# A change to a kernel

A Trainium2 kernel in raw Bass. Each change is traced through the code before it is run; then its result is given, and at the end why.

## The inputs

The reference program's inputs, by name, type and shape:

~~~text
x: float32 [64, 128, 256]
ctx_1024: float32 [64, 128, 256]
L0_attn_in_proj_w: float32 [1288, 256]
L0_attn_conv_w: float32 [768, 1, 4]
L0_attn_conv_b: float32 [768]
L0_attn_norm_w: float32 [512]
L0_attn_out_proj_w: float32 [256, 512]
L0_attn_dt_bias: float32 [8]
L0_attn_A_log: float32 [8]
L0_attn_D_param: float32 [8]
L0_xattn_Wq: float32 [256, 256]
L0_xattn_bq: float32 [256]
L0_xattn_Wk: float32 [256, 256]
L0_xattn_bk: float32 [256]
L0_xattn_Wv: float32 [256, 256]
L0_xattn_bv: float32 [256]
L0_xattn_Wo: float32 [256, 256]
L0_xattn_bo: float32 [256]
L0_ffn_wf: float32 [256, 256]
L0_ffn_uf: float32 [256, 256]
L0_ffn_bf: float32 [256]
L0_ffn_wi: float32 [256, 256]
L0_ffn_ui: float32 [256, 256]
L0_ffn_bi: float32 [256]
L0_ffn_wc: float32 [256, 256]
L0_ffn_uc: float32 [256, 256]
L0_ffn_bc: float32 [256]
L0_ffn_wo: float32 [256, 256]
L0_ffn_uo: float32 [256, 256]
L0_ffn_bo: float32 [256]
L0_ffn_in_c: float32 [256]
L1_attn_w_q: float32 [256, 256]
L1_attn_w_k: float32 [256, 64]
L1_attn_w_v: float32 [256, 64]
L1_attn_w_o: float32 [256, 256]
L1_attn_g: float32 [256]
L1_xattn_Wq: float32 [256, 256]
L1_xattn_bq: float32 [256]
L1_xattn_Wk: float32 [256, 256]
L1_xattn_bk: float32 [256]
L1_xattn_Wv: float32 [256, 256]
L1_xattn_bv: float32 [256]
L1_ffn_gate_w: float32 [8, 256]
L1_ffn_lb_bias: float32 [8]
L1_ffn_expert_gate_w: float32 [8, 128, 256]
L1_ffn_expert_up_w: float32 [8, 128, 256]
L1_ffn_expert_down_w: float32 [8, 256, 128]
L1_ffn_shared_gate_w: float32 [256, 256]
L1_ffn_shared_up_w: float32 [256, 256]
L1_ffn_shared_down_w: float32 [256, 256]
~~~

## The kernel

This version passes the check below. Parts that the changes do not touch are left out, as marked.

~~~python
from contextlib import ExitStack, contextmanager
import numpy as np
import concourse.bass as bass
from concourse import mybir
P = 128
D = 256
DI = 512
NH = 8
HD = 64
CONV = 4
XBC = DI + 2 * P
HEADS = 16
DH = 16
KV = 4
E = 8
# ... lines 16 to 20 left out
I32 = mybir.dt.int32
# ... lines 22 to 27 left out
TOKENS = 64 * P
PAIRS = E * (E - 1) // 2
SLOTS = (TOKENS + PAIRS * (P - 1)) // P
BLANKS = 4 * -(-SLOTS // 4)
R_UP, R_SLOT, R_PAIR, R_STEP, R_TOK, R_END = np.cumsum([C_END, P, 1, PAIRS, 2 * PAIRS, TOKENS // P]).tolist()
ROW = 2 * D + 4
def constant_table():
# ... lines 35 to 54 left out
    pairs = np.array([(E - 1 - j, E - 1 - i) for j in range(E) for i in range(j)])
    t[:, R_STEP:R_STEP + 2 * (PAIRS - 1)] = (D * np.diff(pairs, axis=0)).T.reshape(-1)
    t[:, R_TOK:R_TOK + TOKENS // P] = np.arange(P)[:, None] + P * np.arange(TOKENS // P)[None, :]
# ... lines 58 to 63 stand in the diff
        p_chain p_stats p_min p_act p_nd p_cum p_cumT p_kept p_stored
    """.split(),
    "layer0": """
# ... lines 67 to 69 left out
        m_cur m_xn m_tr m_xnT m_xbc m_raw m_tap m_conv2 m_conv m_z m_ztanh m_zg m_xtanh m_xbcs
        m_xtr m_g m_xt m_xdt m_xd m_gm m_cum m_rel m_exp m_M m_y m_yx m_y2 m_ss m_seed m_rs
# ... lines 72 to 88 stand in the diff
        g_sum
    """.split(),
# ... lines 91 to 102 left out
def decoder(nc, args, xo_dram, cum_dram, table, out):
# ... lines 104 to 107 left out
     gate_w, lb_bias, e_gate, e_up, e_down, sh_gate, sh_up, sh_down) = args
    NB = x.shape[0]
    NT = NB * E
    with ExitStack() as stack:
        def sb(name, shape, dt=F32):
            return stack.enter_context(nc.sbuf_tensor(name, shape, dt))
        S = {name: stack.enter_context(nc.semaphore(name))
             for name in ["const_loaded"] + [f"x_loaded{c}" for c in range(8)]}
        @contextmanager
        def phase(name):
            own = {n: nc.alloc_semaphore(name=n) for n in SIGNALS[name]}
            S.update(own)
            with nc.Block() as block_:
                yield block_
            nc.clear_and_free_semaphores(list(own.values()))
            nc.all_engine_barrier()
        bank = [stack.enter_context(nc.psum_tensor(f"bank{k}", [P, 512], F32)) for k in range(8)]
# ... lines 125 to 146 left out
        def project32(pe, out_, act, w, blocks, n0, n1):
            for k in range(blocks):
                last = pe.matmul(out_, act[:, k, :], w[:, k, n0:n1], start=k == 0, stop=k == blocks - 1)
            return last
# ... lines 151 to 156 left out
        ident = const[:, C_ID:C_ID + P]
        upper = const[:, C_UP:C_UP + P]
# ... lines 159 to 165 left out
        small = sb("small", [P, 96])
        rows = sb("rows", [P, 4 * D])
        WORK, WORKR = 11664, 2560
        work = sb("work", [P, WORK])
# ... lines 170 to 174 left out
        def parts_view(region, base, k, n):
            return region[:, base:base + 2 * k * n].rearrange("p (s k n) -> p s k n", s=2, k=k)
        def plain_view(region, base, k, n):
            return region[:, base:base + k * n].rearrange("p (k n) -> p k n", k=k)
        d_state = sb("d_state", [P, 2, P])
# ... lines 180 to 182 left out
        w_gate = sb("w_gate", [P, 2, E])
        bvr = sb("bvr", [P, 2, 2], F32R)
        col = {}
        at = [0]
# ... lines 187 to 198 left out
        gcol = small_cols("gcol", 2)
        dbq = small_cols("dbq", 2)
        dbk = small_cols("dbk", 2)
        lbb = small_cols("lbb", E)
        bqk_row = rows[:, 0:2 * D]
        bo2_row = rows[:, 2 * D:3 * D]
        bo_row = rows[:, 3 * D:4 * D]
        wpos = [0]
        def wk(n):
            a = work[:, wpos[0]:wpos[0] + n]
            wpos[0] += n
            assert wpos[0] <= WORK, wpos
            return a
# ... lines 212 to 216 left out
            return a
        STAGES = 8
        def weights(pre, scratch, jobs):
            stages = [scratch[:, 512 * k:512 * k + 512] for k in range(STAGES)]
            def sync(e):
                for j, (rows_, n, _, _, _) in enumerate(jobs):
                    if past(j - STAGES + 1): e.wait_ge(S[pre + "_tr"], j - STAGES + 1)
                    e.dma_start(stages[j % STAGES][:, 0:n], rows_).then_inc(S[f"{pre}_load{j % STAGES}"], 16)
            def tensor(e, js=None):
                for j in js or range(len(jobs)):
                    _, n, _, _, sc = jobs[j]
                    scaled = sum(job[4] is not None for job in jobs[:j])
# ... lines 229 to 237 left out
            def scalar(e, js=None):
                for j in js or range(len(jobs)):
                    _, n, dst, f, _ = jobs[j]
                    e.wait_ge(S[pre + "_tr"], j + 1)
                    src = bank[j % 4][:, 0:n].rearrange("p (c r) -> p c r", r=P)
# ... lines 243 to 245 left out
            def vector(e, js=None):
                js = js or range(len(jobs))
                def scale(j):
                    if j < len(jobs) and jobs[j][4] is not None:
                        e.wait_ge(S[f"{pre}_load{j % STAGES}"], 16 * (j // STAGES + 1))
                        st = stages[j % STAGES][:, 0:jobs[j][1]]
                        e.tensor_tensor(st, st, jobs[j][4], ALU.mult).then_inc(S[pre + "_scaled"], 1)
                for j in list(js)[:2]:
                    scale(j)
                for j in js:
                    _, n, dst, f, _ = jobs[j]
                    e.wait_ge(S[pre + "_hi"], j + 1)
                    src = bank[j % 4][:, 0:n].rearrange("p (c r) -> p c r", r=P)
                    plain_, place = dst
                    if plain_:
                        e.tensor_scalar(place(1), src[:, 1:2], f, None, ALU.mult).then_inc(S[pre + "_lo"], 1)
                    else:
                        e.scalar_tensor_tensor(out=place(1), in0=src, scalar=f, in1=place(0).bitcast(F32),
                                               op0=ALU.mult, op1=ALU.subtract).then_inc(S[pre + "_lo"], 1)
                    if j + 2 in js: scale(j + 2)
            return sync, tensor, scalar, vector
        def to(view, r0):
            return False, lambda part: view[:, part, :, r0:r0 + P]
        def plain(view, r0):
            return True, lambda k: view[:, k:k + 1, r0:r0 + P]
# ... lines 271 to 294 left out
        def row_statistics(e, pre, b, src, cols, ready, factor=1.0, add=EPS):
            st, mv, x_, xh_, t_, y_ = cols
# ... lines 297 to 299 left out
            e.bn_stats(st, src).then_inc(S[pre + "_stats"], 1)
# ... lines 301 to 303 left out
            e.wait_ge(S[pre + "_aggr"], b + 1)
# ... lines 305 to 310 stand in the diff
        w_out = parts_view(w0r, 0, 4, D)
        w_cq = parts_view(w0r, 2048, 2, D)
        w_ckv = parts_view(w0r, 3072, 2, 2 * D)
# ... lines 314 to 321 left out
        jobs0 = [(in_proj[r * P:(r + 1) * P, :], D, plain(w_in, r * P), 1.0, None) for r in range(10)]
        for r in range(2):
            jobs0 += [(c_Wq[r * P:(r + 1) * P, :], D, to(w_cq, r * P), 1.0, None),
                      (c_Wk[r * P:(r + 1) * P, :], D, to(w_ckv, r * P), 1.0, None),
                      (c_Wv[r * P:(r + 1) * P, :], D, to(w_ckv, D + r * P), 1.0, None),
                      (c_Wo[r * P:(r + 1) * P, :], D, to(w_co, r * P), 1.0, None),
                      (wo[r * P:(r + 1) * P, :], D, plain(w_rxo, r * P), 1.0, None)]
# ... lines 329 to 334 stand in the diff
        bo2_in = work[:, 768:768 + D]
        CHUNK = max(1, NB // 8)
        stats0 = work[:, 1024:1024 + NB * 6].rearrange("p (b n) -> p b n", n=6)
# ... lines 338 to 350 stand in the diff
            first = p // 4 * CHUNK + p % 4
            return first, first + 4
        with phase("start") as block:
            @block.sync
            def _(e):
# ... lines 356 to 361 stand in the diff
                e.wait_ge(S["p_stored"], 16)
            @block.gpsimd
            def _(e):
                for c in range(NB // CHUNK):
                    e.dma_start(x_res[:, c * CHUNK * D:(c + 1) * CHUNK * D].rearrange("p (b d) -> p b d", d=D),
                                x[c * CHUNK:(c + 1) * CHUNK].rearrange("b t d -> t b d")).then_inc(S[f"x_loaded{c}"], 16)
                for dst, src in ((cw, conv_w.rearrange("(j p) o k -> p j (o k)", p=P)),
                                 (cb, conv_b.rearrange("(j p) -> p j", p=P)),
                                 (expA, A_log.partition_broadcast(P)), (dtb, dt_bias.partition_broadcast(P)),
                                 (dpar, D_param.partition_broadcast(P)),
                                 (gb[:, 0:2], bf.rearrange("(j p) -> p j", p=P)),
                                 (gb[:, 2:4], bi.rearrange("(j p) -> p j", p=P)),
                                 (gb[:, 4:6], bc.rearrange("(j p) -> p j", p=P)),
                                 (inc, in_c.rearrange("(j p) -> p j", p=P)),
                                 (bvc, c_bv.rearrange("(j p) -> p j", p=P)),
                                 (bqk_row[:, 0:D], c_bq.partition_broadcast(P)),
                                 (bqk_row[:, D:2 * D], c_bk.partition_broadcast(P)),
                                 (bo2_in, c_bo.partition_broadcast(P)), (bo_row, bo.partition_broadcast(P)),
                                 (nw_row, norm_w.partition_broadcast(P))):
                    with nc.allow_non_contiguous_dma(reason="small vectors, once"):
                        e.dma_start(dst, src).then_inc(S["small_loaded"], 16)
            @block.tensor
            def _(e):
# ... lines 385 to 413 left out
                for c in range(2):
                    last = e.matmul(small_bank[:, 0:NH], const[:, C_ONE:C_ONE + P], w_dt[:, c, :], start=c == 0, stop=c == 1)
                last.then_inc(S["q_sums"], 1)
                e.wait_ge(S["q_held"], 1)
# ... lines 418 to 424 stand in the diff
                    last = mm3(e, small_bank[:, D:2 * D], (bvr[:, 0, k:k + 1].to_broadcast([P, P]),
# ... lines 426 to 436 stand in the diff
                    e.wait_ge(S["q_tr"], p + 1)
                    if past(p - 3): e.wait_ge(S["q_dt"], p - 3)
                    e.activation(q_x[p % 4].rearrange("p t c i -> p (t c i)"), x_bank[p % 2][:, :], ACT.Copy)\
                        .then_inc(S["q_xT"], 1)
                for p in range(PAIRS_OF_X):
                    take(p)
# ... lines 443 to 455 stand in the diff
            def _(e):
# ... lines 457 to 509 left out
                e.wait_ge(S["bv_hi"], 1)
# ... lines 511 to 517 stand in the diff
                e.tensor_copy(tab3[:, :, 2 * NH:3 * NH], heads_of(dt))
# ... lines 519 to 524 stand in the diff
                e.tensor_copy(tab3[:, :, NH:2 * NH], heads_of(dt_bank[:, 0:NT]))
        wpos[0] = rpos[0] = 0
# ... lines 527 to 554 left out
        c_o_ = layer0_weights.enter_context(nc.sbuf_tensor("c_o_", [P, D], F32))[:, :]
# ... lines 556 to 561 stand in the diff
            two = len(pt_banks) == 2
# ... lines 563 to 601 left out
            def inverse(e, b):
# ... lines 603 to 606 left out
                e.tensor_copy(a_wide.rearrange("p (h d) -> p h d", d=DH),
                              a_ri.unsqueeze(2).to_broadcast([P, HEADS, DH])).then_inc(S[pre + "_rinv"], 1)
# ... lines 609 to 657 left out
        with phase("layer0") as block:
            @block.sync
            def _(e):
                def load_sums(b):
                    if past(b): e.wait_ge(S["m_y"], 2 * b)
                    if past(b): e.wait_ge(S["m_ss"], b)
                    src = cum_dram[b] if isinstance(b, int) else cum_dram[ds(b, 1)].rearrange("o n -> (o n)")
# ... lines 665 to 671 left out
                    e.dma_start(tile(xo_dram, b), r_xo_[:, :]).then_inc(S["r_store"], 16)
# ... lines 673 to 685 left out
            def _(e):
# ... lines 687 to 730 left out
                def c_transpose(b):
# ... lines 732 to 734 left out
                    for c in range(4):
                        src = (c_xn_ if c < 2 else c_ctx_)[:, (c % 2) * P:(c % 2) * P + P]
# ... lines 737 to 845 left out
            def _(e):
# ... lines 847 to 991 left out
            def _(e):
# ... lines 993 to 1035 left out
                def m_weights(b, half):
                    e.wait_ge(S["m_exp"], 2 * b + 1 + half)
                    part = m_E[:, 4 * half:4 * half + 4, :]
# ... lines 1039 to 1176 left out
                    if live(b):
                        r_update(b)
# ... lines 1179 to 1184 stand in the diff
                    e.wait_ge(S["m_cur"], b + 1)
                    if past(2 * b): e.wait_ge(S["m_y"], 2 * b)
                    e.tensor_tensor(m_xdt_.rearrange("p (h d) -> p h d", d=HD), x3,
                                    c_dt.unsqueeze(2).to_broadcast([P, NH, HD]), ALU.mult).then_inc(S["m_xdt"], 1)
                    e.wait_ge(S["m_xdt"], b + 1)
                    e.tensor_tensor(m_xD.rearrange("p (h d) -> p h d", d=HD), x3,
                                    dpar.unsqueeze(2).to_broadcast([P, NH, HD]), ALU.mult).then_inc(S["m_xd"], 1)
                def rotate(b):
# ... lines 1193 to 1195 left out
                    e.tensor_tensor(c_rot_.rearrange("p (h o d) -> p h o d", o=2, d=DH // 2),
                                    c_qk.rearrange("p (h o d) -> p h o d", o=2, d=DH // 2)[:, :, ::-1, :],
                                    const[:, C_SIN:C_SIN + DH].rearrange("p (o d) -> p o d", o=2).unsqueeze(1)
                                    .to_broadcast([P, 2 * HEADS, 2, DH // 2]), ALU.mult).then_inc(S["c_rot"], 1)
# ... lines 1200 to 1204 left out
                def step(i):
# ... lines 1206 to 1216 left out
                    b = i - 1
# ... lines 1218 to 1293 stand in the diff
        s_xn_ = wk(D)
        s_T = wr(2 * D).rearrange("p (s k t) -> p s k t", s=2, k=2)
        NR = D + 2 * KV * DH
# ... lines 1297 to 1315 left out
        g_T = wk(D)
# ... lines 1317 to 1328 stand in the diff
                def load_context(b):
                    if past(b): e.wait_ge(S["d_tr"], b)
                    e.dma_start(d_ctx_, tile(ctx, b)).then_inc(S["d_ctx"], 16)
                def step(i):
                    b = i
                    if live(b):
                        load_output(b)
                    b = i - 2
                    if live(b):
                        load_context(b)
# ... lines 1339 to 1344 stand in the diff
                    for c in range(2):
                        last = e.transpose(bank[0][:, c * P:c * P + P], s_xn_[:, c * P:c * P + P], ident)
                    last.then_inc(S["s_tr"], 1)
                def s_project(b):
                    e.wait_ge(S["s_lo"], b + 1)
                    project(e, bank[0][:, 0:NQ], s_T, w_sqkv, 2, 0, NQ).then_inc(S["s_qkv"], 1)
                def s_turn_qk(b):
                    e.wait_ge(S["s_qr"], 2 * b + 2)
                    e.wait_ge(S["s_v"], b + 1)
                    for c in range(3):
                        last = e.transpose(bank[0][:, c * P:c * P + P], s_qr_[:, c * P:c * P + P], ident)
                    last.then_inc(S["s_qtr"], 1)
                def s_out(b):
                    e.wait_ge(S["s_olo"], b + 1)
                    project(e, bank[1][:, D:2 * D], s_oT, w_so, 2, 0, D).then_inc(S["s_proj"], 1)
                def d_transpose(b):
# ... lines 1361 to 1364 left out
                    for c in range(4):
                        src = (d_xn_ if c < 2 else d_ctx_)[:, (c % 2) * P:(c % 2) * P + P]
                        last = e.transpose(bank[5][:, c * P:c * P + P], src, ident)
                    last.then_inc(S["d_tr"], 1)
                def d_project(b):
# ... lines 1370 to 1375 left out
                    project32(e, bank[6][:, 0:D], d_T[:, 2:4, :], w_dv, 2, 0, D).then_inc(S["d_vmm"], 1)
# ... lines 1377 to 1382 left out
                def d_turn(b):
                    e.wait_ge(S["d_exp"], b + 1)
                    e.transpose(bank[6][:, 0:P], d_P_, ident).then_inc(S["d_ptr"], 1)
# ... lines 1386 to 1461 left out
            def _(e):
# ... lines 1463 to 1546 left out
            def _(e):
                def lo(pre, b, dst, src, high):
                    e.wait_ge(S[pre + "hi"], b + 1)
                    e.tensor_tensor(dst, src, high.bitcast(F32), ALU.subtract).then_inc(S[pre + "lo"], 1)
# ... lines 1551 to 1554 left out
                def s_head(b):
                    e.wait_ge(S["s_xo"], 16 * (b + 1))
                    if past(b): e.wait_ge(S["s_x3"], b)
                    e.tensor_tensor(s_h_, s_xo_, v_row, ALU.add).then_inc(S["s_u"], 1)
                def s_join(b):
                    e.wait_ge(S["s_h"], b + 1)
                    e.tensor_tensor(x_res[:, ds(b * D, D)], s_h_, x_res[:, ds(b * D, D)], ALU.add).then_inc(S["s_x3"], 1)
# ... lines 1562 to 1567 left out
                def s_rotary(b):
                    e.wait_ge(S["s_qkv"], b + 1)
                    if past(b): e.wait_ge(S["s_qtr"], b)
                    rf = const[:, C_RF:C_RF + DH]
                    e.tensor_tensor(s_qr_[:, 0:D].rearrange("p (h d) -> p h d", d=DH),
                                    bank[0][:, 0:D].rearrange("p (h d) -> p h d", d=DH),
                                    rf.unsqueeze(1).to_broadcast([P, HEADS, DH]), ALU.mult).then_inc(S["s_qr"], 1)
# ... lines 1575 to 1579 left out
                    last.then_inc(S["s_qr"], 1)
                def s_residual(b):
                    e.wait_ge(S["s_proj"], b + 1)
                    e.wait_ge(S["s_xn"], b + 1)
# ... lines 1584 to 1602 left out
                def g_norm(b):
                    e.wait_ge(S["g_rs"], b + 1)
                    e.tensor_scalar(tab[:, ds(b * TAB + 3 * NH, 1)], g_cols[1][:, 0:1], 1.0, None, ALU.mult)
                    e.tensor_scalar(tab[:, ds(b * TAB + 3 * NH + 1, 1)], g_cols[5], 1.0, None, ALU.mult)
                    normed("g", b, g_xn_, x_res[:, ds(b * D, D)], g_cols, "g_tr", b)
                def g_logits(b):
# ... lines 1609 to 1614 stand in the diff
                        normed("s", b, s_xn_, x_res[:, ds(b * D, D)], s_cols, "s_tr", b)
# ... lines 1616 to 1667 left out
                        d_residual(b)
# ... lines 1669 to 1682 stand in the diff
                    e.wait_ge(S["d_xn"], b + 1)
                    e.tensor_tensor(x_res[:, ds(b * D, D)], x_res[:, ds(b * D, D)], dbv_row, ALU.add).then_inc(S["d_x4b"], 1)
                def step(i):
                    b = i - 13
                    if live(b):
                        newton("g", b, g_cols)
                    b = i - 11
                    if live(b):
                        newton("d", b, d_cols)
                        add_bias(b)
                    b = i - 8
# ... lines 1694 to 1710 stand in the diff
        wpos[0] = rpos[0] = 4096
        def by_tile(a):
            return a.rearrange("p (b e) -> p b e", e=E)
# ... lines 1714 to 1730 left out
        wpos[0] = WORK - 4 * NB
# ... lines 1732 to 1735 left out
        with phase("route") as block:
            @block.sync
            def _(e):
                e.dma_start(t_table, table[:, C_END:R_END]).then_inc(S["t_table"], 16)
                w2[0](e)
                e.wait_ge(S["w2_tr"], len(jobs2))
                w3[0](e)
            @block.tensor
            def _(e):
                w2[1](e)
                e.wait_ge(S["t_hot"], 1)
                for q in range(PAIRS):
                    last = e.matmul(bank[7][0:NB, SPARE + q:SPARE + q + 1], t_hot[:, :, q], const[:, C_ONE:C_ONE + 1],
                                    start=True, stop=True)
                last.then_inc(S["t_tiles"], 1)
                e.wait_ge(S["t_prefix"], 1)
                for g in range(4):
                    e.matmul(bank[4 + g][:, 0:SPARE], r_up, t_hot[:, 16 * g:16 * g + 16, :], start=True, stop=False)
                    e.matmul(bank[4 + g][:, 0:SPARE], const[0:NB, C_ONE:C_ONE + P], t_prod[0:NB, 16 * g:16 * g + 16, :],
                             start=False, stop=True)
                e.matmul(bank[4][:, SPARE:SPARE + PAIRS], const[0:NB, C_ONE:C_ONE + P], t_tiles[0:NB], start=True, stop=True)\
                    .then_inc(S["t_rank"], 1)
                e.wait_ge(S["w2_lo"], len(jobs2))
                w3[1](e)
                e.wait_ge(S["t_sums"], 1)
                e.matmul(bank[5][:, SPARE:SPARE + 2 * E], const[:, C_ONE:C_ONE + P], t_sums, start=True, stop=True)\
                    .then_inc(S["t_tot"], 1)
                e.wait_ge(S["t_owner"], 1)
                for c in range(2):
                    last = e.transpose(bank[6][0:1, c * P:c * P + SLOTS], t_owner[0:SLOTS, c:c + 1], ident[0:SLOTS, 0:SLOTS])
                last.then_inc(S["t_ownT"], 1)
            @block.scalar
            def _(e):
                e.activation(t_s, logits, ACT.Exp, scale=-1.0).then_inc(S["t_sig"], 1)
                w2[2](e)
                w3[2](e)
            @block.vector
            def _(e):
# ... lines 1774 to 1806 left out
                e.tensor_tensor(t_hot, t_id.unsqueeze(2).to_broadcast([P, NB, PAIRS]),
                                r_pair.unsqueeze(1).to_broadcast([P, NB, PAIRS]), ALU.is_equal).then_inc(S["t_hot"], 1)
# ... lines 1809 to 1811 left out
                e.tensor_tensor(t_prod[0:NB], r_up[0:NB, 0:NB].unsqueeze(2).to_broadcast([NB, NB, PAIRS]),
                                t_tiles[0:NB].unsqueeze(1).to_broadcast([NB, NB, PAIRS]), ALU.mult).then_inc(S["t_prefix"], 1)
# ... lines 1814 to 1821 left out
                for g in range(4):
                    of = slice(16 * g, 16 * g + 16)
# ... lines 1824 to 1841 left out
                e.tensor_reduce(t_sums[:, E:2 * E], t_mask.rearrange("p b e -> p e b"), AX.X, ALU.add).then_inc(S["t_sums"], 1)
# ... lines 1843 to 1856 left out
        wpos[0] = rpos[0] = 0
        f_row = wk(8 * ROW).rearrange("p (r d) -> p r d", r=8)
        k_row = f_row
        f_T = [wr(2 * D).rearrange("p (s k t) -> p s k t", s=2, k=2) for _ in range(2)]
        f_hT = [wr(2 * D).rearrange("p (s k t) -> p s k t", s=2, k=2) for _ in range(2)]
# ... lines 1862 to 1868 stand in the diff
            first = -(-(lag + ring) // ring) * ring
# ... lines 1870 to 1890 left out
        with phase("experts") as block:
            @block.sync
            def _(e):
                for r in range(RF):
                    e.wait_ge(S[f"f_put{r}"], 16 * (NB // RF))
                def load(i, r, turn):
                    if used(i, RK):
                        e.wait_ge(S[f"k_put{r}"], 16 * turn)
                        e.sem_inc(S["sp_passed"], 1)
                    src = slots.rearrange("(s p) d -> s p d", p=P)
                    src = src[i] if isinstance(i, int) else src[ds(i, 1)].rearrange("o p d -> p (o d)")
                    e.dma_start(k_row[:, r, :], src).then_inc(S[f"k_row{r}"], 16)
                rounds(e, SLOTS, RK, LK, lambda stage: stage(0, load))
                for r in range(RK):
                    e.wait_ge(S[f"k_put{r}"], 16 * len(range(r, SLOTS, RK)))
            @block.tensor
            def _(e):
                def transpose(i, r, turn):
                    q = r % 2
                    e.wait_ge(S["f_xn"], i + 1)
                    if used(i, 2): e.wait_ge(S["f_lo"], i - 1)
                    for c in range(2):
                        last = e.transpose(bank[6 + q][:, c * P:c * P + P], f_row[:, r, c * P:c * P + P], ident)
                    last.then_inc(S["f_tr"], 1)
# ... lines 1915 to 1926 left out
                def down(i, r, turn):
                    q = r % 2
                    e.wait_ge(S["f_hlo"], i + 1)
# ... lines 1930 to 1936 stand in the diff
                    stage(2, up)
# ... lines 1938 to 1961 left out
                def k_up(i, r, turn):
# ... lines 1963 to 1965 left out
                    for x_ in range(2):
                        of = ds(column[r, x_], 2 * P)
# ... lines 1968 to 1978 left out
                def k_down(i, r, turn):
                    q = r % 2
                    e.wait_ge(S["k_hlo"], i + 1)
                    if used(i, 2): e.wait_ge(S["k_y"], i - 1)
# ... lines 1983 to 1989 stand in the diff
                    stage(4, k_up)
# ... lines 1991 to 1994 left out
            def _(e):
# ... lines 1996 to 2042 left out
            def _(e):
                def norm(i, r, turn):
# ... lines 2045 to 2048 left out
                    src = where[:, i] if isinstance(i, int) else where[:, ds(i, 1)].rearrange("p o f -> p (o f)")
# ... lines 2050 to 2116 left out
            def _(e):
                last_slot, last_token = e.to_reg(SLOTS * P - 1), e.to_reg(TOKENS - 1)
                def scatter(i, r, turn):
                    e.wait_ge(S["f_x6"], i + 1)
                    e.sem_inc(S["pool_passed"], 1)
                    e.indirect_dma_start(slots, bass.IndirectOffsetOnAxis(f_row[:, r, 2 * D + 3:ROW].bitcast(I32), 0),
                                         f_row[:, r, :], None, bounds_check=last_slot).then_inc(S[f"f_put{r}"], 16)
                rounds(e, NB, RF, LF, lambda stage: stage(5, scatter))
                def spread(i, r, turn):
                    e.wait_ge(S["k_y"], i + 1)
                    e.sem_inc(S["pool_passed"], 1)
                    e.indirect_dma_start(tokens_out,
                                         bass.IndirectOffsetOnAxis(k_row[:, r, 2 * D + 2:2 * D + 3].bitcast(I32), 0),
                                         k_y_[:, r, :], None, bounds_check=last_token, oob_is_err=False).then_inc(S[f"k_put{r}"], 16)
                rounds(e, SLOTS, RK, LK, lambda stage: stage(7, spread))
# ... lines 2132 to 2142 left out
def kernel(**inputs):
# ... lines 2144 to 2148 left out
    for name in _INS:
        a = _np.ascontiguousarray(inputs[name])
        arrays[f"in_{name}"] = a
        args.append(nc.dram_tensor(f"in_{name}", a.shape, mybir.dt.from_np(a.dtype), kind="ExternalInput").ap())
# ... lines 2153 to 2160 left out
~~~

## The check

Each version is built for the chip and then run in the instruction-level simulator with its race detector on. The run must end, and the outputs must be finite and agree with the reference within bounds. A version can fail by a data race, a semaphore race, a deadlock, NaN or inf, wrong values, a read of memory that it has not written, or a refusal by the build. The simulator fills memory that was never written with NaN and refuses most reads of bytes that still belong to an earlier tile.

## Change 1, to the kernel above

~~~diff
--- before.py
+++ after.py
@@ -58,6 +58,7 @@
     return t
 SIGNALS = {
     "start": """
+        l1_small l1_wg l1_whi l1_wlo b_gate q_gate
         dt_loaded small_loaded halved bias_rows_ready bo2_mm start_state bv_hi bv_lo expA_ready
         w0_load0 w0_load1 w0_load2 w0_load3 w0_load4 w0_load5 w0_load6 w0_load7 w0_scaled w0_tr w0_hi w0_lo
         q_zero q_dtw q_wdt q_sums q_tr q_xT q_dt q_held q_dtT
@@ -72,17 +73,13 @@
         m_ytr m_yhi m_ylo m_out m_x1 c_stats c_aggr c_seed c_rs c_xn c_ctx c_x1b c_tr c_hi c_lo c_q
         c_kv c_kb c_qb c_v c_rot c_cos c_qr c_qtr c_kT c_qT c_sc c_max c_exp c_ptr c_pt c_pv
         c_rec c_rinv c_rtr c_rT c_o c_ohi c_olo c_proj c_x2 r_stats r_aggr r_seed r_rs r_xn r_tr r_xnT r_fi
-        r_tfi r_go r_tg r_xo r_store r_a r_b r_d
-    """.split(),
-    "between": """
-        w1_load0 w1_load1 w1_load2 w1_load3 w1_load4 w1_load5 w1_load6 w1_load7 w1_scaled w1_tr w1_hi w1_lo b_v b_vrow b_gate l1_small
-        l1_wg l1_whi l1_wlo
+        r_tfi r_go r_tg r_xo r_store r_a r_b r_d blank_ready blank
     """.split(),
     "layer1": """
         s_shift s_guess s_n1 s_n2 s_n3 s_n4 s_n5 s_n6 s_n7 s_n8 s_n9 s_n10 s_n11
         d_shift d_guess d_n1 d_n2 d_n3 d_n4 d_n5 d_n6 d_n7 d_n8 d_n9 d_n10 d_n11
         g_shift g_guess g_n1 g_n2 g_n3 g_n4 g_n5 g_n6 g_n7 g_n8 g_n9 g_n10 g_n11
-        blank_ready blank s_xo s_u s_h s_x3 s_stats s_aggr s_seed s_rs s_xn s_tr s_hi s_lo s_qkv s_qr s_v s_qtr s_kT
+        b_v b_vrow l1_bias s_xo s_u s_h s_x3 s_stats s_aggr s_seed s_rs s_xn s_tr s_hi s_lo s_qkv s_qr s_v s_qtr s_kT
         s_qT s_sc s_max s_exp s_ptr s_pt s_ptv s_pv s_rec s_rinv s_rtr s_rT s_o s_ohi s_olo s_proj s_x4
         d_stats d_aggr d_seed d_rs d_xn d_ctx d_x4b d_tr d_xcT d_qk d_vmm d_qk_sb d_v d_sc d_max
         d_nmax d_exp d_ptr d_pt d_pv d_rinv d_x5 g_stats g_aggr g_seed g_rs g_xn g_tr g_xnT g_lg
@@ -305,6 +302,15 @@
             if past(b): e.wait_ge(S[pre + "_rs"], b)
             e.tensor_scalar(x_, mv[:, 1:2], factor, add, ALU.mult, ALU.add).then_inc(S[pre + "_seed"], 1)
             rsqrt_seed(e, pre, b, x_, xh_, t_, y_)
+        w1p = sb("w1p", [P, 2048])
+        w_uo = plain_view(w1p, 0, 2, D)
+        w_dq = plain_view(w1p, 512, 2, D)
+        w_dk = plain_view(w1p, 1024, 2, D)
+        w_dv = plain_view(w1p, 1536, 2, D)
+        NQ = D + 2 * KV * DH
+        w_s = sb("w_s", [P, 4 * NQ + 4 * D], F32R)
+        w_sqkv = parts_view(w_s, 0, 2, NQ)
+        w_so = parts_view(w_s, 4 * NQ, 2, D)
         layer0_weights = ExitStack()
         w0r = layer0_weights.enter_context(nc.sbuf_tensor("w0r", [P, 6144], F32R))
         w0p = layer0_weights.enter_context(nc.sbuf_tensor("w0p", [P, 6144], F32))
@@ -329,6 +335,11 @@
             for g, (wx, wu) in enumerate(ff):
                 jobs0 += [(wx[r * P:(r + 1) * P, :], D, plain(w_rx, g * D + r * P), 1.0, None),
                           (wu[r * P:(r + 1) * P, :], D, plain(w_ru, g * D + r * P), 0.5, None)]
+        for r in range(2):
+            jobs0 += [(uo[r * P:(r + 1) * P, :], D, plain(w_uo, r * P), 0.5, None),
+                      (d_Wq[r * P:(r + 1) * P, :], D, plain(w_dq, r * P), 1.0, None),
+                      (d_Wk[r * P:(r + 1) * P, :], D, plain(w_dk, r * P), 1.0, None),
+                      (d_Wv[r * P:(r + 1) * P, :], D, plain(w_dv, r * P), 1.0, None)]
         jobs0 += [(out_proj[r * P:(r + 1) * P, :], DI, to(w_out, r * P), 1.0, nw_row) for r in range(2)]
         w0 = weights("w0", stage0, jobs0)
         dt_stage = work[0:NH, 512:512 + D]
@@ -338,13 +349,17 @@
         pn = work[:, 1408:1408 + 4 * NB].rearrange("p (k b) -> p k b", k=4)
         q_w = work[:, 1664:1664 + 8 * 32].rearrange("p (j c n) -> p j c n", j=4, c=2)
         q_x = [work[:, 6144 + 512 * k:6656 + 512 * k].rearrange("p (t c i) -> p t c i", t=2, c=2) for k in range(4)]
-        pdt = [work[:, 8192 + 512 * k:8704 + 512 * k] for k in range(4)]
+        pdt = [work[:, 6144 + 512 * k:6656 + 512 * k] for k in range(4)]
         cumT = work[:, 10240:10752]
         q_dtT = work[:, 10752:11264]
         mean_all, rstd_all = tab3[:, :, 3 * NH], tab3[:, :, 3 * NH + 1]
         dt_bank, turned_bank, small_bank = bank[4], bank[5], bank[7]
         x_bank = [bank[5], bank[6]]
         PAIRS_OF_X = NB // 2
+        LATE = len(jobs0) - 2
+        qkv_raw = work[:, 8192:8192 + 2 * NQ].rearrange("p (k n) -> p k n", k=2)
+        so_raw = work[:, 8192 + 2 * NQ:8192 + 2 * NQ + 2 * D].rearrange("p (k n) -> p k n", k=2)
+        gate_stage = work[0:E, 11264:11264 + D]
         def heads_of(a):
             return a.rearrange("p (b h) -> p b h", h=NH)
         def pair_of(p):
@@ -356,6 +371,17 @@
                 e.dma_start(const[:, :], table[:, 0:C_END]).then_inc(S["const_loaded"], 16)
                 e.dma_start(dt_stage, in_proj[DI + XBC:DI + XBC + NH, :]).then_inc(S["dt_loaded"], 16)
                 w0[0](e)
+                for dst, src in ((qkv_raw[:, :, 0:D], s_wq.rearrange("(k p) n -> p k n", p=P)),
+                                 (qkv_raw[:, :, D:D + KV * DH], s_wk.rearrange("(k p) n -> p k n", p=P)),
+                                 (qkv_raw[:, :, D + KV * DH:NQ], s_wv.rearrange("(k p) n -> p k n", p=P)),
+                                 (so_raw, s_wo.rearrange("(k p) n -> p k n", p=P)),
+                                 (gcol, s_g.rearrange("(j p) -> p j", p=P)),
+                                 (dbq, d_bq.rearrange("(j p) -> p j", p=P)),
+                                 (dbk, d_bk.rearrange("(j p) -> p j", p=P)),
+                                 (lbb, lb_bias.partition_broadcast(P)),
+                                 (gate_stage, gate_w)):
+                    with nc.allow_non_contiguous_dma(reason="small vectors, once"):
+                        e.dma_start(dst, src).then_inc(S["l1_small"], 16)
                 e.wait_ge(S["p_kept"], 1)
                 e.dma_start(cum_dram.rearrange("(k c) (h t) -> (c h) k t", k=NT // P, h=NH),
                             cumT.rearrange("p (k t) -> p k t", t=P)).then_inc(S["p_stored"], 16)
@@ -418,7 +444,17 @@
                 for q in range(4):
                     last = e.transpose(turned_bank[:, q * P:q * P + P], q_dtT[:, q * P:q * P + P], ident)
                 last.then_inc(S["q_dtT"], 1)
+                e.wait_ge(S["p_nd"], 1)
+                e.matmul(dt_bank[:, 0:NT], upper, pdt[3], start=True, stop=True).then_inc(S["p_cum"], 1)
+                for k in range(0, NT, P):
+                    last = e.matmul(bank[6][:, k:k + P], pdt[3][:, k:k + P], upper, start=True, stop=True)
+                last.then_inc(S["p_cumT"], 1)
                 w0[1](e, range(PAIRS_OF_X, len(jobs0)))
+                e.wait_ge(S["l1_small"], 9 * 16)
+                for c in range(2):
+                    last = e.transpose(small_bank[:, 2 * NH + c * E:2 * NH + c * E + E], gate_stage[:, c * P:c * P + P],
+                                       ident[0:E, 0:E])
+                last.then_inc(S["q_gate"], 1)
                 e.wait_ge(S["bv_lo"], 1)
                 e.wait_ge(S["w0_lo"], len(jobs0))
                 for k in range(2):
@@ -426,11 +462,6 @@
                                                            bvr[:, 1, k:k + 1].to_broadcast([P, P])),
                                (w_co[:, 0, k, :], w_co[:, 1, k, :]), k == 0, k == 1)
                 last.then_inc(S["bo2_mm"], 1)
-                e.wait_ge(S["p_nd"], 1)
-                e.matmul(dt_bank[:, 0:NT], upper, pdt[3], start=True, stop=True).then_inc(S["p_cum"], 1)
-                for k in range(0, NT, P):
-                    last = e.matmul(bank[6][:, k:k + P], pdt[3][:, k:k + P], upper, start=True, stop=True)
-                last.then_inc(S["p_cumT"], 1)
             @block.scalar
             def _(e):
                 def take(p):
@@ -443,13 +474,19 @@
                     w0[2](e, [p])
                 e.wait_ge(S["q_dt"], PAIRS_OF_X)
                 e.activation(q_dtT, dt_bank[:, :], ACT.Copy).then_inc(S["q_held"], 1)
-                w0[2](e, range(PAIRS_OF_X, len(jobs0)))
                 e.wait_ge(S["small_loaded"], 15 * 16)
                 e.activation(expA, expA, ACT.Exp).then_inc(S["expA_ready"], 1)
                 e.wait_ge(S["p_min"], 1)
                 e.activation(pdt[1], pdt[1], ACT.Exp).then_inc(S["p_chain"], 1)
                 e.wait_ge(S["p_chain"], 1)
                 e.activation(pdt[3], pdt[1], ACT.Ln, bias=const[:, C_ONE:C_ONE + 1]).then_inc(S["p_act"], 1)
+                w0[2](e, range(PAIRS_OF_X, len(jobs0)))
+                e.wait_ge(S["q_gate"], 1)
+                e.activation(w_gate[:, :, :], small_bank[:, 2 * NH:2 * NH + 2 * E].rearrange("p (k n) -> p k n", k=2),
+                             ACT.Copy).then_inc(S["b_gate"], 1)
+                e.wait_ge(S["l1_wg"], 1)
+                e.activation(w_sqkv[:, 0], qkv_raw, ACT.Copy).then_inc(S["l1_whi"], 1)
+                e.activation(w_so[:, 0], so_raw, ACT.Copy).then_inc(S["l1_whi"], 1)
                 e.wait_ge(S["p_cumT"], 1)
                 e.activation(cumT, bank[6][:, :], ACT.Copy).then_inc(S["p_kept"], 1)
             @block.vector
@@ -511,7 +548,12 @@
                 e.tensor_tensor(bvr[:, 1, :], bvc, bvr[:, 0, :].bitcast(F32), ALU.subtract).then_inc(S["bv_lo"], 1)
                 e.wait_ge(S["halved"], 2)
                 e.tensor_copy(d_state[:, :, :], inc.unsqueeze(2).to_broadcast([P, 2, P])).then_inc(S["start_state"], 1)
-                w0[3](e, range(PAIRS_OF_X, len(jobs0)))
+                e.wait_ge(S["l1_small"], 9 * 16)
+                for k in range(2):
+                    e.tensor_tensor(so_raw[:, k, k * P:k * P + P], so_raw[:, k, k * P:k * P + P], ident, ALU.add)
+                for k in range(2):
+                    last = e.tensor_scalar(qkv_raw[:, k, :], qkv_raw[:, k, :], gcol[:, k:k + 1], None, ALU.mult)
+                last.then_inc(S["l1_wg"], 1)
                 e.wait_ge(S["expA_ready"], 1)
                 e.wait_ge(S["p_act"], 1)
                 link(e.scalar_tensor_tensor(out=dt, in0=v, scalar=0.0, in1=nd, op0=ALU.max, op1=ALU.add))
@@ -519,6 +561,10 @@
                 link(e.tensor_tensor(heads_of(nd), heads_of(dt), expA.unsqueeze(1).to_broadcast([P, NB, NH]),
                                      ALU.mult))
                 e.tensor_copy(tab3[:, :, 0:NH], heads_of(nd)).then_inc(S["p_nd"], 1)
+                w0[3](e, range(PAIRS_OF_X, len(jobs0)))
+                e.wait_ge(S["l1_whi"], 2)
+                e.tensor_tensor(w_sqkv[:, 1], qkv_raw, w_sqkv[:, 0].bitcast(F32), ALU.subtract)
+                e.tensor_tensor(w_so[:, 1], so_raw, w_so[:, 0].bitcast(F32), ALU.subtract).then_inc(S["l1_wlo"], 1)
                 e.wait_ge(S["bo2_mm"], 1)
                 e.tensor_tensor(bo2_row, small_bank[:, D:2 * D], bo2_in, ALU.add).then_inc(S["bias_rows_ready"], 1)
                 e.wait_ge(S["p_cum"], 1)
@@ -556,6 +602,8 @@
         c_oT = wr(2 * D).rearrange("p (s k t) -> p s k t", s=2, k=2)
         r_xn_ = wk(D)
         r_T = wk(D).rearrange("p (k t) -> p k t", k=2)
+        slots = nc.dram_tensor("pair_rows", (BLANKS * P, ROW), F32, kind="Internal").ap()
+        blank = wk(D + 4)
         def head_cols(blk, odd, g):
             return blk * NH + 2 * g + odd
         def attention_stage(pre, qT, kT, vx, kv_of, Pb, PT, rT, sc_banks, pt_banks, o_bank, o_free):
@@ -1179,6 +1227,16 @@
                 pipeline(e, 5, step)
             @block.gpsimd
             def _(e):
+                e.memset(blank, 0.0).then_inc(S["blank_ready"], 1)
+                e.wait_ge(S["blank_ready"], 1)
+                e.iota(blank[:, D + 2:D + 3].bitcast(I32), [[0, 1]], base=TOKENS, channel_multiplier=1)\
+                    .then_inc(S["blank_ready"], 1)
+                e.wait_ge(S["blank_ready"], 2)
+                for k in range(4):
+                    rows_k = slots.rearrange("(s k p) d -> k p s d", k=4, p=P)[k]
+                    for at, n, of in ((0, D, 0), (D, D, 0), (2 * D, 4, D)):
+                        e.dma_start(rows_k[:, :, at:at + n], blank[:, of:of + n].unsqueeze(1).to_broadcast([P, BLANKS // 4, n]))\
+                            .then_inc(S["blank"], 16)
                 def scale_tokens(b):
                     x3 = m_xt_.rearrange("p (h d) -> p h d", d=HD)
                     e.wait_ge(S["m_xt"], b + 1)
@@ -1218,76 +1276,12 @@
                     if live(b):
                         scale_tokens(b)
                 pipeline(e, 5, step)
+                e.wait_ge(S["blank"], 12 * 16)
         layer0_weights.close()
-        w1r = sb("w1r", [P, 15360], F32R)
-        w1p = sb("w1p", [P, 2048])
-        w_sqkv = parts_view(w1r, 0, 2, D + 2 * KV * DH)
-        w_so = parts_view(w1r, 1536, 2, D)
+        w1r = sb("w1r", [P, 10240 + 10 * D], F32R)
         w_gu = parts_view(w1r, 0, 2, 10 * 2 * P)
-        w_dn = parts_view(w1r, 10240, 10, D)
-        w_uo = plain_view(w1p, 0, 2, D)
-        w_dq = plain_view(w1p, 512, 2, D)
-        w_dk = plain_view(w1p, 1024, 2, D)
-        w_dv = plain_view(w1p, 1536, 2, D)
+        w_dnp = [w[:, at:at + 10 * D].rearrange("p (j d) -> p j d", d=D) for w, at in ((w1r, 10240), (w_s, 0))]
         v_row, dbv_row = rows[:, 0:D], rows[:, D:2 * D]
-        NQ = D + 2 * KV * DH
-        qkv_stage = work[:, 0:2 * NQ].rearrange("p (k n) -> p k n", k=2)
-        so_stage = work[:, 768:768 + 2 * D].rearrange("p (k n) -> p k n", k=2)
-        gate_stage = work[0:E, 1280:1280 + D]
-        jobs1 = []
-        for r in range(2):
-            jobs1 += [(uo[r * P:(r + 1) * P, :], D, plain(w_uo, r * P), 0.5, None),
-                      (d_Wq[r * P:(r + 1) * P, :], D, plain(w_dq, r * P), 1.0, None),
-                      (d_Wk[r * P:(r + 1) * P, :], D, plain(w_dk, r * P), 1.0, None),
-                      (d_Wv[r * P:(r + 1) * P, :], D, plain(w_dv, r * P), 1.0, None)]
-        w1 = weights("w1", work[:, 2048:6144], jobs1)
-        with phase("between") as block:
-            @block.sync
-            def _(e):
-                for dst, src in ((qkv_stage[:, :, 0:D], s_wq.rearrange("(k p) n -> p k n", p=P)),
-                                 (qkv_stage[:, :, D:D + KV * DH], s_wk.rearrange("(k p) n -> p k n", p=P)),
-                                 (qkv_stage[:, :, D + KV * DH:NQ], s_wv.rearrange("(k p) n -> p k n", p=P)),
-                                 (so_stage, s_wo.rearrange("(k p) n -> p k n", p=P)),
-                                 (gcol, s_g.rearrange("(j p) -> p j", p=P)),
-                                 (dbq, d_bq.rearrange("(j p) -> p j", p=P)),
-                                 (dbk, d_bk.rearrange("(j p) -> p j", p=P)),
-                                 (dbv_row, d_bv.partition_broadcast(P)), (lbb, lb_bias.partition_broadcast(P)),
-                                 (gate_stage, gate_w)):
-                    with nc.allow_non_contiguous_dma(reason="small vectors, once"):
-                        e.dma_start(dst, src).then_inc(S["l1_small"], 16)
-                w1[0](e)
-            @block.tensor
-            def _(e):
-                w1[1](e)
-                e.wait_ge(S["l1_small"], 160)
-                for c in range(2):
-                    last = e.transpose(bank[4][:, c * E:c * E + E], gate_stage[:, c * P:c * P + P], ident[0:E, 0:E])
-                last.then_inc(S["w1_tr"], 1)
-                e.wait_ge(S["w1_lo"], len(jobs1))
-                project32(e, bank[5][:, 0:D], d_state[:, :, :], w_uo, 2, 0, D).then_inc(S["b_v"], 1)
-            @block.scalar
-            def _(e):
-                w1[2](e)
-                e.wait_ge(S["w1_tr"], len(jobs1) + 1)
-                e.activation(w_gate[:, :, :], bank[4][:, 0:2 * E].rearrange("p (k n) -> p k n", k=2), ACT.Copy)\
-                    .then_inc(S["b_gate"], 1)
-                e.wait_ge(S["l1_wg"], 1)
-                e.activation(w_sqkv[:, 0], qkv_stage, ACT.Copy).then_inc(S["l1_whi"], 1)
-                e.activation(w_so[:, 0], so_stage, ACT.Copy).then_inc(S["l1_whi"], 1)
-            @block.vector
-            def _(e):
-                e.wait_ge(S["l1_small"], 160)
-                for k in range(2):
-                    e.tensor_tensor(so_stage[:, k, k * P:k * P + P], so_stage[:, k, k * P:k * P + P], ident, ALU.add)
-                for k in range(2):
-                    last = e.tensor_scalar(qkv_stage[:, k, :], qkv_stage[:, k, :], gcol[:, k:k + 1], None, ALU.mult)
-                last.then_inc(S["l1_wg"], 1)
-                w1[3](e)
-                e.wait_ge(S["l1_whi"], 2)
-                e.tensor_tensor(w_sqkv[:, 1], qkv_stage, w_sqkv[:, 0].bitcast(F32), ALU.subtract)
-                e.tensor_tensor(w_so[:, 1], so_stage, w_so[:, 0].bitcast(F32), ALU.subtract).then_inc(S["l1_wlo"], 1)
-                e.wait_ge(S["b_v"], 1)
-                e.tensor_tensor(v_row, bank[5][:, 0:D], bo_row, ALU.add).then_inc(S["b_vrow"], 1)
         wpos[0] = rpos[0] = 0
         s_xo_ = wk(D)
         s_h_ = wk(D)
@@ -1317,12 +1311,10 @@
         g_mr = tiny[:, 60:62]
         att1 = attention_stage("s", s_qT_, s_kT_.unsqueeze(1).to_broadcast([P, 2, P]), s_vx, lambda h: h % KV,
                                s_P, s_PT, s_rT_, [bank[2], bank[3]], [bank[4], bank[7]], bank[1], "s_x4")
-        slots = nc.dram_tensor("pair_rows", (BLANKS * P, ROW), F32, kind="Internal").ap()
-        wpos[0] = WORK - ROW
-        blank = wk(ROW).unsqueeze(1)
         with phase("layer1") as block:
             @block.sync
             def _(e):
+                e.dma_start(dbv_row, d_bv.partition_broadcast(P)).then_inc(S["l1_bias"], 16)
                 def load_output(b):
                     if past(b): e.wait_ge(S["s_u"], b)
                     e.dma_start(s_xo_, tile(xo_dram, b)).then_inc(S["s_xo"], 16)
@@ -1339,6 +1331,7 @@
                 pipeline(e, 2, step)
             @block.tensor
             def _(e):
+                project32(e, bank[5][:, 0:D], d_state[:, :, :], w_uo, 2, 0, D).then_inc(S["b_v"], 1)
                 def s_transpose(b):
                     e.wait_ge(S["s_xn"], b + 1)
                     if past(b): e.wait_ge(S["s_qT"], 2 * b)
@@ -1609,6 +1602,9 @@
                     e.wait_ge(S["g_sum"], b + 1)
                     e.tensor_tensor(tab[:, ds(b * TAB, E)], bank[5][:, D:D + E], lbb, ALU.add).then_inc(S["g_lg"], 1)
                 e.memset(s_vx, 0.0)
+                e.wait_ge(S["b_v"], 1)
+                e.tensor_tensor(v_row, bank[5][:, 0:D], bo_row, ALU.add).then_inc(S["b_vrow"], 1)
+                e.wait_ge(S["b_vrow"], 1)
                 def step(i):
                     b = i - 2
                     if live(b):
@@ -1669,14 +1665,7 @@
                 pipeline(e, 7, step)
             @block.gpsimd
             def _(e):
-                e.memset(blank, 0.0).then_inc(S["blank_ready"], 1)
-                e.wait_ge(S["blank_ready"], 1)
-                e.iota(blank[:, 0, 2 * D + 2:2 * D + 3].bitcast(I32), [[0, 1]], base=TOKENS, channel_multiplier=1)\
-                    .then_inc(S["blank_ready"], 1)
-                e.wait_ge(S["blank_ready"], 2)
-                for k in range(4):
-                    e.dma_start(slots.rearrange("(s k p) d -> k p s d", k=4, p=P)[k],
-                                blank.to_broadcast([P, BLANKS // 4, ROW])).then_inc(S["blank"], 16)
+                e.wait_ge(S["l1_bias"], 16)
                 def newton(pre, b, cols):
                     rsqrt_newton(e, pre, b, cols[3], cols[4], cols[5])
                 def add_bias(b):
@@ -1694,17 +1683,18 @@
                     if live(b):
                         newton("s", b, s_cols)
                 pipeline(e, 13, step)
-                e.wait_ge(S["blank"], 64)
+        def to_down(x0, n, r0):
+            return False, lambda part: w_dnp[part][:, x0:x0 + n, r0:r0 + P]
         jobs2 = []
         for r in range(2):
             jobs2 += [(sh_gate[r * P:(r + 1) * P, :], D, to(w_gu, (16 + 2 * r) * P), 1.0, None),
                       (sh_up[r * P:(r + 1) * P, :], D, to(w_gu, (17 + 2 * r) * P), 1.0, None),
-                      (sh_down[r * P:(r + 1) * P, :], D, to(w_dn[:, :, E:E + 2, :], r * P), 1.0, None)]
+                      (sh_down[r * P:(r + 1) * P, :], D, to_down(E, 2, r * P), 1.0, None)]
         jobs3 = []
         for x_ in range(E):
             jobs3 += [(e_gate[x_], D, to(w_gu, x_ * 2 * P), 1.0, None), (e_up[x_], D, to(w_gu, (2 * x_ + 1) * P), 1.0, None)]
             for r in range(2):
-                jobs3.append((e_down[x_, r * P:(r + 1) * P, :], P, to(w_dn[:, :, x_:x_ + 1, :], r * P), 1.0, None))
+                jobs3.append((e_down[x_, r * P:(r + 1) * P, :], P, to_down(x_, 1, r * P), 1.0, None))
         jobs2, jobs3 = jobs2 + jobs3[:6], jobs3[6:]
         w2 = weights("w2", work[:, 0:4096], jobs2)
         w3 = weights("w3", work[:, 0:4096], jobs3)
@@ -1862,7 +1852,7 @@
         f_t = [wk(2 * P).rearrange("p (x i) -> p x i", x=2) for _ in range(2)]
         f_h_ = [wk(2 * P).rearrange("p (x i) -> p x i", x=2) for _ in range(2)]
         k_y_ = wk(8 * D).rearrange("p (r d) -> p r d", r=8)
-        w_dn2 = w_dn.rearrange("p s j d -> p s (j d)")
+        w_dn2 = [w.rearrange("p j d -> p (j d)") for w in w_dnp]
         tokens_out = out.rearrange("b t d -> (b t) d")
         assert wpos[0] <= WORK - 4 * NB
         def rounds(e, n, ring, lag, step, ahead=None):
@@ -1930,7 +1920,7 @@
                     if used(i, 2): e.wait_ge(S["f_x6"], i - 1)
                     for j in range(2):
                         last = mm3(e, bank[4 + q][:, 0:D], (f_hT[q][:, 0, j, :], f_hT[q][:, 1, j, :]),
-                                   (w_dn[:, 0, E + j, :], w_dn[:, 1, E + j, :]), j == 0, j == 1)
+                                   (w_dnp[0][:, E + j, :], w_dnp[1][:, E + j, :]), j == 0, j == 1)
                     last.then_inc(S["f_acc"], 1)
                 def shared(stage):
                     stage(1, transpose)
@@ -1983,7 +1973,7 @@
                     for x_ in range(2):
                         of = ds(column[r, x_], D)
                         last = mm3(e, bank[4 + q][:, 0:D], (f_hT[q][:, 0, x_, :], f_hT[q][:, 1, x_, :]),
-                                   (w_dn2[:, 0, of], w_dn2[:, 1, of]), x_ == 0, x_ == 1)
+                                   (w_dn2[0][:, of], w_dn2[1][:, of]), x_ == 0, x_ == 1)
                     last.then_inc(S["k_acc"], 1)
                 def slot(stage):
                     stage(3, k_transpose)
~~~

### Trace

1. The diff, hunk by hunk.
- SIGNALS: phase "between" goes; `l1_small l1_wg l1_whi l1_wlo b_gate q_gate` join "start", `blank_ready blank` join "layer0", `b_v b_vrow l1_bias` join "layer1".
- New SBUF `w1p` (2048 columns) and `w_s` (4*384+1024 = 2560 columns), both live from the start phase.
- `jobs0` gains eight jobs (uo, d_Wq, d_Wk, d_Wv, twice) before the two out_proj jobs.
- `pdt` moves to work 6144..8191, on top of `q_x`; `qkv_raw` (8192..8959), `so_raw` (8960..9471) and `gate_stage` (11264..11519) are new.
- Start phase, sync: nine DMAs on `l1_small` are issued after `w0[0](e)`.
- Start phase, tensor: the p_cum and p_cumT matmuls move before the w0 tail, and gate transposes into bank 7 columns 16..31 are added after it.
- Start phase, scalar: the w0 tail moves after `p_act`; the gate copy and high parts are added.
- Start phase, vector: the l1 scaling comes before the `expA_ready` wait, and the w0 tail comes after `p_nd`.
- Layer0: `slots` and `blank`, with gpsimd blank stores in three column pieces.
- "between" is removed; `w1r` shrinks to 12800 columns and `w_dn` splits into `w_dnp` over `w1r` and `w_s`.
- Layer1: the `b_v` matmul in bank 5, `v_row`, and the `dbv_row` load. Route and experts take the new views.

2. Size of `jobs0`. There are 10 in_proj jobs, then for each r in range(2) five jobs (cq, ck, cv, co, wo) and two per entry of `ff`. The length of `ff` is on a line left out, but it is bounded. `NB` is 64 (`TOKENS = 64 * P`, and `t_hot` is walked 4 times 16), so `PAIRS_OF_X` is 32, and the scalar loop runs `w0[2](e, [p])` for p = 0..31. Before the change the list must therefore hold at least 32 jobs: 10 + 10 + 4*len(ff) + 2 >= 32 gives len(ff) >= 3. The biases bf, bi, bc also suggest three. With three, the old length is 34 and the new length is 42; any longer `ff` only raises it.

3. Do the stage buffers still cycle? Sync in `weights` runs `if past(j - STAGES + 1): e.wait_ge(S[pre + "_tr"], j - STAGES + 1)` with STAGES = 8.
- j = 0..7: no wait, since j - 7 is at most 0.
- j = 8 waits `w0_tr` >= 1.
- j = 33, the last one before the change, waits for 26.
- j = 39 waits for 32.
- j = 40 waits for 33, and j = 41 waits for 34.

Each is a wait in sync's own stream, so nothing behind it is issued until it is met.

4. Who raises `w0_tr` to 33? The transposes of jobs 0..31 belong to the pair loop, since the remainder is `w0[1](e, range(PAIRS_OF_X, len(jobs0)))`, which starts at job 32. The pair loop itself is left out, but the explicit range leaves jobs 32..41 to the tail. So before the tail `w0_tr` stands at 32; job 32's transpose supplies 33.

5. What stands before the tail on tensor? In order: the q_dtT transposes, `e.wait_ge(S["p_nd"], 1)`, the p_cum matmul, the p_cumT matmuls, then `w0[1](e, range(PAIRS_OF_X, ...))`. Before the change the tail came ahead of the `p_nd` wait. Now job 32 cannot be transposed until `p_nd` reaches 1.

6. Who raises `p_nd`? Vector does: `e.tensor_copy(tab3[:, :, 0:NH], heads_of(nd)).then_inc(S["p_nd"], 1)`. Ahead of it in the same stream, right after the start_state copy, stands the new `e.wait_ge(S["l1_small"], 9 * 16)`. All nine DMAs must land before vector goes on to `l1_wg`, `expA_ready`, `p_act` and `p_nd`.

7. Who raises `l1_small`? Only the sync loop of nine `e.dma_start(dst, src).then_inc(S["l1_small"], 16)`, written after `w0[0](e)`. Gpsimd's start stream holds the x and small loads and does not touch it. So the first l1 DMA is issued only after sync passes j = 40 and j = 41, which need `w0_tr` at 33 and 34.

8. Does this close a cycle? Sync at j = 40 waits for job 32's transpose. Tensor waits for `p_nd` ahead of that transpose. Vector waits for `l1_small` 144 ahead of `p_nd`. Sync would issue those DMAs only after j = 40.
- Is there another source? `w0_tr` is in the start phase's own list, and the gate transposes signal `q_gate`, not `w0_tr`.
- Could scalar break it? Scalar raises `p_act` after `p_chain`, then stops in its tail at `w0_tr` 33; it raises neither `p_nd` nor `l1_small`.

The loop holds on every schedule. Had L been 40 or less, the last wait would be at most 32 and the cycle would vanish; step 2 rules that out.

9. Does the new `pdt` overwrite live `q_x`? Scalar waits for `q_dt` 32 before `q_held`, and tensor waits for `q_held` before turning `q_dtT`. The vector line that first writes `pdt` is left out, so the order is plausible but not fully printed.

10. Bank 7. Tensor signals `q_gate`; scalar then reads columns 16..31 of bank 7, while tensor waits only for `bv_lo` and `w0_lo` before the bo2 matmuls write columns 256..511 of the same bank. The Trainium skill's PSUM page says that two engines collide per bank and quadrant, even at disjoint columns. `w0_lo` comes from vector after scalar's last `w0_hi`, but scalar's gate read comes after that `w0_hi`, so no semaphore orders the read before the matmul. By time, vector's last 512-column pass probably outlasts scalar's 16-column read. This is a possible conflict, and it lies after the tail, behind the blockage.

11. Later phases.
- `b_v` in layer1 is waited for before bank 5 is read, and `b_vrow` is waited for before the steps.
- `l1_bias` guards `dbv_row` on gpsimd.
- The blank pieces cover columns 0..255, 256..511 and 512..515; blank's column D+2 falls at 2D+2, where `spread` reads the token index.
- 12 stores of 16 match `12 * 16`.
- `w_s` holds 2560 = 10*D columns for `w_dnp[1]`, written in route after layer1 has finished with it.

These close.

12. Weighing. The cycle sync, tensor, vector, sync is certain and is met in the first phase, ahead of the possible bank 7 conflict. The forecast is a deadlock in "start": sync held at weight load 40, tensor at `p_nd`, vector at `l1_small`.

Verdict before the run: it deadlocks (chance of passing: 3 in 100).

### Result

The version deadlocked.

~~~text
DeadlockException: Deadlock detected!
simulate(): machine quiescent with 41 timeline(s) still parked — deadlock:
  core 0 I-1092: parked on SemWait { wait: SyncWait { sync_type: semaphore, id: 109, ant_name: Some("l1_small"), wait_mode: sem_ge_imm, wait_value: Some(144), wait_reg: None }, receive_overhead_ns: 7 }
  core 0 I-1149: parked on SemWait { wait: SyncWait { sync_type: semaphore, id: 96, ant_name: Some("barrier_Pool_Activation_PE_DVE_SP_gather"), wait_mode: sem_ge_imm, wait_value: Some(4), wait_reg: None }, receive_overhead_ns: 8 }
  core 0 I-127: parked on SemWait { wait: SyncWait { sync_type: semaphore, id: 133, ant_name: Some("w0_tr"), wait_mode: sem_ge_imm, wait_value: Some(33), wait_reg: None }, receive_overhead_ns: 0 }
  core 0 I-633: parked on SemWait { wait: SyncWait { sync_type: semaphore, id: 149, ant_name: Some("p_nd"), wait_mode: sem_ge_imm, wait_value: Some(1), wait_reg: None }, receive_overhead_ns: 29 }
[cut]
~~~

## Trying a fix

Step 8 found this cycle. In the message `l1_small` at 144 is vector's wait, `w0_tr` at 33 sync's at load 40, and `p_nd` at 1 tensor's. Vector's scaling must leave the path to `p_nd`. Step 10's unordered bank 7 read also needs tensor to wait for `b_gate`.

~~~diff
--- before.py
+++ after.py
@@ -456,4 +456,5 @@
                                        ident[0:E, 0:E])
                 last.then_inc(S["q_gate"], 1)
+                e.wait_ge(S["b_gate"], 1)
                 e.wait_ge(S["bv_lo"], 1)
                 e.wait_ge(S["w0_lo"], len(jobs0))
@@ -549,10 +550,4 @@
                 e.wait_ge(S["halved"], 2)
                 e.tensor_copy(d_state[:, :, :], inc.unsqueeze(2).to_broadcast([P, 2, P])).then_inc(S["start_state"], 1)
-                e.wait_ge(S["l1_small"], 9 * 16)
-                for k in range(2):
-                    e.tensor_tensor(so_raw[:, k, k * P:k * P + P], so_raw[:, k, k * P:k * P + P], ident, ALU.add)
-                for k in range(2):
-                    last = e.tensor_scalar(qkv_raw[:, k, :], qkv_raw[:, k, :], gcol[:, k:k + 1], None, ALU.mult)
-                last.then_inc(S["l1_wg"], 1)
                 e.wait_ge(S["expA_ready"], 1)
                 e.wait_ge(S["p_act"], 1)
@@ -563,4 +558,10 @@
                 e.tensor_copy(tab3[:, :, 0:NH], heads_of(nd)).then_inc(S["p_nd"], 1)
                 w0[3](e, range(PAIRS_OF_X, len(jobs0)))
+                e.wait_ge(S["l1_small"], 9 * 16)
+                for k in range(2):
+                    e.tensor_tensor(so_raw[:, k, k * P:k * P + P], so_raw[:, k, k * P:k * P + P], ident, ALU.add)
+                for k in range(2):
+                    last = e.tensor_scalar(qkv_raw[:, k, :], qkv_raw[:, k, :], gcol[:, k:k + 1], None, ALU.mult)
+                last.then_inc(S["l1_wg"], 1)
                 e.wait_ge(S["l1_whi"], 2)
                 e.tensor_tensor(w_sqkv[:, 1], qkv_raw, w_sqkv[:, 0].bitcast(F32), ALU.subtract)
~~~

Vector now reaches `p_nd` and its weight tail without `l1_small`, so tensor can supply `w0_tr` 33 and 34 and sync can issue the nine loads. Scalar waits for `l1_wg` only after its own tail and `b_gate`, so neither moved wait closes a new cycle. No buffer or count changes. The remaining risk is a race that the deadlock hid, in the reused `work` columns or in the later phases, where some lines are left out. Chance of passing: 82 in 100.

The patched version passed the check.

The run confirms that the deadlock is gone; the patched version was not run on a chip. The patch cures the cycle and keeps the change. It gives up scaling ahead of vector's weight tail. The statement above that vector's scaling "must leave the path to `p_nd`" is too strong: issuing the nine loads before sync's wait at load 40 would also open the cycle. The `b_gate` wait was not tested alone, so the run does not prove it needed.

## Why change 1 failed

Each queue stops at its own wait, as the code's in-order streams show, so a wait is safe only if its supplier needs nothing queued behind it. Before the change tensor's tail preceded the `p_nd` wait, and the start phase had no `l1_small` wait. A chip would hang too (not run); the Trainium skill's page on debugging hangs names unsatisfiable semaphore waits as a cause.

The trace in hindsight. Step 8 decided it by joining steps 3, 5, 6 and 7, which hold.

Step 2 took the length of `ff` from a lower bound; the parked wait for 33 settles that a job 40 exists. Step 4 rested on the left-out pair loop, and the result fits it. Step 9 rested on a left-out vector line; the patched version keeps that layout and passed.

Step 10's possible conflict, the gate read in bank 7 against the bo2 matmuls, was not reached. In the patched version `e.wait_ge(S["b_gate"], 1)` orders the matmuls after the read. No run had that wait missing and got as far, so whether the check would have reported it stays open. Step 10's estimate of timing was a guess (not run).

To carry over. When a load is queued behind a ring of staged loads, or a consumer's work is moved behind another wait, compute the ring's last wait value and follow who supplies it. Check that the supplier does not itself depend on a load still queued behind that ring.
